# A change to a kernel

A Trainium2 kernel in raw Bass. Each change is traced through the code before it is run; then its result is given, and at the end why.

## The inputs

From the reference program:

~~~python
kernel_name = 'mk_xattn_seq_d2_seqx_r8_2d439c'
~~~

The reference program's inputs, by name, type and shape:

~~~text
x: float32 [8, 56, 256]
ctx_2048: float32 [8, 1500, 256]
mask_BxS2_bf1: bool [8, 1500]
L0_xattn_Wq: float32 [256, 256]
L0_xattn_Wk: float32 [256, 256]
L0_xattn_Wv: float32 [256, 256]
L0_xattn_Wo: float32 [256, 256]
L0_xattn_ln_gamma: float32 [256]
L0_xattn_ln_beta: float32 [256]
L0_xattn_gate: float32 [1]
L1_xattn_ln1_scale: float32 [256]
L1_xattn_ln1_offset: float32 [256]
L1_xattn_wq1: float32 [256, 2048]
L1_xattn_bq1: float32 [2048]
L1_xattn_wk1: float32 [256, 2048]
L1_xattn_bk1: float32 [2048]
L1_xattn_wv1: float32 [256, 2048]
L1_xattn_bv1: float32 [2048]
L1_xattn_wo1: float32 [2048, 256]
L1_xattn_bo1: float32 [256]
L1_xattn_bias_k1: float32 [1, 1, 16, 128]
L1_xattn_bias_v1: float32 [1, 1, 16, 128]
L1_xattn_ln2_scale: float32 [256]
L1_xattn_ln2_offset: float32 [256]
L1_xattn_wq2: float32 [256, 2048]
L1_xattn_bq2: float32 [2048]
L1_xattn_wk2: float32 [256, 2048]
L1_xattn_bk2: float32 [2048]
L1_xattn_wv2: float32 [256, 2048]
L1_xattn_bv2: float32 [2048]
L1_xattn_wo2: float32 [2048, 256]
L1_xattn_bo2: float32 [256]
L1_xattn_bias_k2: float32 [1, 1, 16, 128]
L1_xattn_bias_v2: float32 [1, 1, 16, 128]
L1_xattn_ln_mlp_scale: float32 [256]
L1_xattn_ln_mlp_offset: float32 [256]
L1_xattn_w_fc1: float32 [256, 1024]
L1_xattn_b_fc1: float32 [1024]
L1_xattn_w_fc2: float32 [1024, 256]
L1_xattn_b_fc2: float32 [256]
~~~

## The kernel

This version passes the check below. Parts that the changes do not touch are left out, as marked.

~~~python
from contextlib import ExitStack
import concourse.bass as bass
from concourse import mybir
F32 = mybir.dt.float32
F32R = mybir.dt.float32r
U8 = mybir.dt.uint8
ALU = mybir.AluOpType
ACT = mybir.ActivationFunctionType
AX = mybir.AxisListType
P = 128
B = 8
TQ = 56
D = 256
DH = D // P
S = 1500
H = 16
HD0 = D // H
K = 128
NQ = B * TQ
ROWS = H * TQ
TILES = ROWS // P
GT = B * TILES
CH = -(-S // P)
TAIL = S - (CH - 1) * P
SB = S // 3
GRP = CH // 3
F = 1024
EPS = 1e-5
QC = 2 * TQ
NS = 4
KC = S // CH
UNITS = (TILES + 1) // 2
NU = B * UNITS
GROUPS = [CH // 2 if u < UNITS - 1 else CH // GRP for u in range(UNITS)]
G_AT = [sum(GROUPS[:u]) for u in range(UNITS + 1)]
W = 2 * P
CW = 2 * D + 2
H_EARLY = (TILES - 3) * P // TQ
PAIRS = H // 2
PW = 2 * HD0
QR = 2 * TQ
K3 = 3 * PW + 1
SLOTS = PAIRS
K_AT = {0: (0, 0), 1: (1, 0), 2: (0, 1), 3: (1, 1), 4: (0, 2), 5: (1, 2)}
# ... lines 45 to 51 stand in the diff
GT0 = B * PAIRS
def build(nc, io):
    with ExitStack() as ctx:
        def sb(name, shape, dt=F32):
            return ctx.enter_context(nc.sbuf_tensor(name, shape, dt))
        def sem(name):
            return ctx.enter_context(nc.semaphore(name))
        ps = ctx.enter_context(nc.psum_tensor("ps", [P, 8, 512], F32))
        def at(t, off, *shape):
            n = 1
            for s in shape:
                n *= s
            v = t[:, off:off + n]
            if len(shape) == 2:
                v = v.rearrange("p (a b) -> p a b", b=shape[1])
            if len(shape) == 3:
                v = v.rearrange("p (a b c) -> p a b c", b=shape[1], c=shape[2])
            if len(shape) == 4:
                v = v.rearrange("p (a b c d) -> p a b c d", b=shape[1], c=shape[2], d=shape[3])
            return v
        xt = sb("xt", [P, DH, NQ])
        raw_t = sb("raw_t", [P, DH, S])
        raw = sb("raw", [P, CH, D])
        ct = sb("ct", [P, 2, DH, S], F32R)
        ident = sb("ident", [P, P])
        mean_w = sb("mean_w", [P, P])
        vec = sb("vec", [P, 64])
        gate_t = sb("gate_t", [P, 2])
        kc = sb("kc", [P, 2, 2, H])
        hb = sb("hb", [P, 4, H])
        bn = sb("bn", [P, CH, 6])
        mv = sb("mv", [P, 2, CH])
        mv_row = sb("mv_row", [CH, P])
        mhalf = sb("mhalf", [P, CH])
        with ExitStack() as first:
            def zb(name, shape, dt=F32):
                return first.enter_context(nc.sbuf_tensor(name, shape, dt))
            v3_0 = zb("v3_0", [P, CH * 2 * D + 2], F32R)
            wk_s = zb("wk_s", [P, DH, 2, D], F32R)
            wv_s = zb("wv_s", [P, DH, 2, D], F32R)
            khl = zb("khl", [P, DH, 2, S], F32R)
            k3 = zb("k3", [K3, PAIRS, S], F32R)
            v3_1 = zb("v3_1", [P, CH * 2 * D + 2], F32R)
            v3 = [v3_0, v3_1]
            prob0 = zb("prob0", [P, 2, CH * P])
            pt0 = zb("pt0", [P, CH, 2 * QR], F32R)
            q3 = zb("q3", [K3, PAIRS, QR], F32R)
            kst = zb("kst", [P, 2, 512])
            o_c = zb("o_c", [P, 4, NQ])
            ost = zb("ost", [2 * PW, QR])
            neg0 = zb("neg0", [QR, 2])
            rsum8 = zb("rsum8", [QR, 2, PAIRS])
            rinv8 = zb("rinv8", [QR, 2, PAIRS])
            ra = zb("ra", [QR, 2, 4, TQ])
            sel = zb("sel", [QR, 2, P])
            rowh = zb("rowh", [QR, 2])
            bsel = zb("bsel", [QR, TQ])
            rbc = zb("rbc", [P, 4, TQ])
# ... lines 110 to 150 left out
        mrow = ra[0:B * MC, 0, :, :].rearrange("k g q -> k (g q)")[:, 0:S // MC]
        mask_u8 = rbc[0:B * MC, :, :].rearrange("k g q -> k (g q)").bitcast(U8)[:, 0:S // MC]
# ... lines 153 to 180 left out
        names = (
# ... lines 182 to 189 left out
            "zch", "zcl", "zcv", "zkp", "zks", "zkh", "zkl", "zkv", "zvp", "zvh", "zvl",
            "zs", "zneg", "zexp", "ztr", "zph", "zpl", "zpv", "zoe", "zoc", "zrr", "zra", "zrb", "zre", "zon",
# ... lines 192 to 231 left out
        def qo_head(h):
            v = qo[:, :, :].rearrange("p e (b r) -> p e b r", b=B)
            return v[:, :, :, bass.ds(h * TQ, TQ)]
        def key_weights(i, h):
            e, b, at0 = (1, h % B, HPB * TQ * 2 * (h // B)) if i == 1 else (h // B, h % B, 0)
            at0 = ROWS * b + at0 + 3 * 64
            return qo[:, e, at0:at0 + D]
# ... lines 239 to 254 left out
        MAX_BANK = [7 if u < UNITS - 1 else 5 for u in range(UNITS)]
        def after(b, u, n=1):
# ... lines 257 to 265 left out
        def whole_batches(eng, slot, full, keys, plain):
            slot(0, 0, 0, full)
            def batch(b, n, kind, after):
                for t in range(1, SLOTS):
# ... lines 270 to 277 left out
            batch(6, 0, keys, plain)
            batch(7, 1, plain, None)
        @block.sync
        def _(sp):
# ... lines 282 to 305 left out
            def stack(b, p, fresh):
# ... lines 307 to 314 left out
                sp.dma_start(f(q3[0:K3 - 1, p, :]).rearrange("k (a q) -> k a q", q=TQ), src).then_inc(done, 16)
# ... lines 316 to 408 left out
            sp.wait_ge(s["zpv"], SLOTS * (B - 1))
# ... lines 410 to 414 left out
            for i in (1, 2):
# ... lines 416 to 432 left out
                for first, end, k in ((0, GT - 3, 0), (GT - 3, GT, 1)):
# ... lines 434 to 439 left out
                    for p0 in (0, 32, 64):
# ... lines 441 to 444 left out
                        else:
                            sp.dma_start(pb_f[p0 + H_EARLY:p0 + H, (B - 1) * TQ:NQ], src[H_EARLY:H, B - 1, :])\
# ... lines 447 to 466 left out
        def _(pool):
# ... lines 468 to 490 left out
            def keys(b, n, jc, j, done):
                v = slice(SB * j, SB * (j + 1))
                wait_apart(pool, s["zks"], 6 * b + n + 1)
# ... lines 494 to 499 left out
            def spread(b, n):
                pool.wait_ge(s["zrr"], b + 1)
                if not zero(b):
                    pool.wait_ge(s["zrb"], b)
                pool.tensor_tensor(ra[:, :, :, :],
                                   bsel[:, :].rearrange("k (a g q) -> k a g q", a=1, g=1).to_broadcast([QR, 2, 4, TQ]),
                                   rinv8[:, n, :].rearrange("k (g a o) -> k a g o", a=2, o=1)
                                   .to_broadcast([QR, 2, 4, TQ]), ALU.mult).then_inc(s["zra"], 1)
            def normalise(b):
                wait_apart(pool, s["zre"], b + 1)
                wait_apart(pool, s["zoc"], SLOTS * (b + 1))
                v = o_c[:, :, bass.ds(TQ * b, TQ)]
                pool.tensor_tensor(v, v, rbc[:, :, :], ALU.mult).then_inc(s["zon"], 1)
# ... lines 513 to 520 left out
            def slot(b, t, n, kind):
                if t in K_AT and kind != "plain":
# ... lines 523 to 525 left out
                if t == 2 and not zero(b):
                    spread(b - 1, 1 - n)
# ... lines 528 to 540 left out
                if kind == "plain" and t == 4:
                    pool.wait_ge(s["wo_hi"], 1)
                    low(wo_s[:, 1, :, :], wo_raw, wo_s[:, 0, :, :]).then_inc(s["wo_lo"], 1)
                if kind == "plain" and t in (2, 3, 5):
                    ct_low_next((2, 3, 5).index(t))
                if kind == "plain" and t in (5, 6):
                    weight_low("a", 1, t - 5)
                if kind == "plain" and t == SLOTS - 1:
                    spread(b, n)
# ... lines 550 to 569 left out
            whole_batches(pool, slot, "full", "keys", "plain")
# ... lines 571 to 627 left out
                for n in (0, 1):
                    extra_value(i, n)
                for n in range(2, H):
                    extra_value(i, n)
                    if n + 1 < H:
                        weight_low("o", i, n + 1)
                for n in range(NS - 1):
                    weight_low(*NEXT["o", i], n)
            norm(2)
            for n in range(NS - 1, F // P):
                weight_low("m", 0, n)
        def three(eng, out, w_hi, w_lo, x_hi, x_lo, start, stop):
            eng.matmul(out, w_hi, x_hi, start=start, stop=False, skip_group_check=True)
            eng.matmul(out, w_hi, x_lo, start=False, stop=False, skip_group_check=True)
            return eng.matmul(out, w_lo, x_hi, start=False, stop=stop, skip_group_check=True)
        @block.tensor
        def _(pe):
            drain(pe, 1)
            def turn_stats(b):
                pe.wait_ge(s["std_ready"], 2 * b + 2)
                pe.transpose(ps[0:CH, 7, 256:256 + P], mv[:, 1, :], ident[:, :]).then_inc(s["stat_t"], 1)
            pe.wait_ge(s["w0_lo"], 1)
            pe.wait_ge(s["x_lo"], 1)
            for jc in range(DH):
                for e in range(DH):
                    v = slice(P * jc, P * (jc + 1))
                    mm = three(pe, ps[:, jc, 0:NQ], wq_s[:, 0, e, v], wq_s[:, 1, e, v], xs[:, 0, e, :], xs[:, 1, e, :],
                               e == 0, e == DH - 1)
                mm.then_inc(s["q0"], 1)
                if jc == 0:
                    turn_stats(0)
            for n in (0, 1):
                pe.wait_ge(s["wg"], n + 1)
                for e in range(DH):
                    mm = pe.matmul(ps[:, 2 + n, 0:D], mean_w[:, :], w0[:, 1 + n, e, :], start=e == 0, stop=e == DH - 1)
                mm.then_inc(s["w_mean"], 1)
            pe.wait_ge(s["wz"], 1)
            pe.wait_ge(s["g0_in"], 32)
            for g in range(4):
                for e in range(DH):
                    mm = pe.matmul(ps[:, 4, g:g + 1], wvz[:, e, P * g:P * (g + 1)], V["b0"][:, e:e + 1], start=e == 0,
                                   stop=e == DH - 1)
            mm.then_inc(s["b0_sum"], 1)
            def keys(b, n, jc, j, bank):
                pe.wait_ge(s["zch"], 3 * b + j + 1)
                if zero(b):
                    pe.wait_ge(s["zcv" if j < 2 else "zcl"], (1, 2, 1)[j])
                else:
                    pe.wait_ge(s["zcl"], 3 * b + j - 1)
                v, w = slice(SB * j, SB * (j + 1)), slice(P * jc, P * (jc + 1))
                for e in range(DH):
# ... lines 679 to 685 stand in the diff
                    if V_NEEDS[n] == 3:
# ... lines 687 to 700 stand in the diff
                    pe.wait_ge(s["zexp"], g)
                for j in range(3):
                    mm = pe.matmul(ps[0:QR, j, 0:SB], q3[:, t, :], k3[:, t, SB * j:SB * (j + 1)], start=True, stop=True)
                mm.then_inc(s["zs"], 1)
            def transposes(g, t, k):
                if k == 0:
                    pe.wait_ge(s["zexp"], g + 1)
                if k == 0 and not zero(g):
                    pe.wait_ge(s["zpl"], 3 * g)
                if k == 2:
                    pe.wait_ge(s["zpl"], 3 * g + 1)
                for c in range(GRP * k, GRP * (k + 1)):
                    mm = pe.transpose(ps[:, 3 + k % 2, (c % GRP) * QR:(c % GRP) * QR + QR],
                                      prob0[0:QR, t % 2, c * P:(c + 1) * P], ident[0:QR, 0:QR])
                mm.then_inc(s["ztr"], 1)
            def weighted(b, t, g, n):
                if not isinstance(g, int) or g:
                    pe.wait_ge(s["zoc"], g)
                if t == 0:
                    pe.wait_ge(s["zvh"], 6 * (b + 1))
                    pe.wait_ge(s["zvl"], 6 * (b + 1))
                for c in range(CH):
                    m = P if c < CH - 1 else TAIL
                    if c % GRP == 0:
                        pe.wait_ge(s["zph"], 3 * g + c // GRP + 1)
                        pe.wait_ge(s["zpl"], 3 * g + c // GRP + 1)
                    v = 2 * D * c + 2 * PW * t
# ... lines 728 to 739 stand in the diff
                if not (kind == "plain" and t == SLOTS - 1):
                    scores(b if t < SLOTS - 1 else b + 1, (t + 1) % SLOTS, g + 1)
                if t or later:
                    transposes(g - 1, (t - 1) % SLOTS, 2)
                if t in K_AT and kind != "plain":
# ... lines 745 to 750 stand in the diff
                    weighted(b if t else b - 1, (t - 1) % SLOTS, g - 1, n if t else 1 - n)
                transposes(g, t, 0)
                transposes(g, t, 1)
# ... lines 754 to 772 stand in the diff
                    pe.wait_ge(s["zks"], n - 1)
                keys(0, n, *K_FIRST[n], (5, 3)[n % 2])
                if n == 1:
                    pe.wait_ge(s["stat_row"], 1)
                    turn_stats(1)
            pe.wait_ge(s["b0_ready"], 1)
            for n in range(6):
                if n >= 2:
                    pe.wait_ge(s["zvl"], n - 1)
                if n == 4:
                    scores(0, 0, 0)
                values(0, n, (6, 4)[n % 2])
            pe.wait_ge(s["zks"], 6)
            pe.wait_ge(s["zvl"], 6)
            whole_batches(pe, slot, "full", "keys", "plain")
            transposes(GT0 - 1, SLOTS - 1, 2)
            weighted(B - 1, SLOTS - 1, GT0 - 1, 1)
            pe.wait_ge(s["wo_hi"], 1)
            pe.wait_ge(s["wo_lo"], 1)
            for g in range(4):
                pe.wait_ge(s["os_hi"], g + 1)
                pe.wait_ge(s["os_lo"], g + 1)
                for e in range(DH):
                    v = slice(P * e, P * (e + 1))
                    mm = three(pe, ps[:, e, 0:NQ], wo_s[:, 0, g, v], wo_s[:, 1, g, v], o_s[:, 0, g, :], o_s[:, 1, g, :],
                               g == 0, g == 3)
            mm.then_inc(s["y_done"], 1)
            def scores(i, b, u, j):
                bc, q = (i - 1) * B + b, q_buf[u]
                for k in (0, 1):
                    v = slice(KC * (2 * j + k), KC * (2 * j + k + 1))
                    out = ps[0:KC, j, W * k:W * (k + 1)]
                    for e in range(DH):
                        if pair(u):
                            mm = three(pe, out, ct[:, 0, e, v], ct[:, 1, e, v], q[:, 0, e, :], q[:, 1, e, :], e == 0,
                                       e == DH - 1)
                        else:
                            pe.matmul(out, ct[:, 0, e, v], q[:, e, :, :].rearrange("p s r -> p (s r)"), start=e == 0,
                                      stop=False, skip_group_check=True)
                            mm = pe.matmul(out[:, 0:P], ct[:, 1, e, v], q[:, e, 0, :], start=False, stop=e == DH - 1,
                                           skip_group_check=True)
                mm.then_inc(s["scores"], 1)
            def all_scores(i, b, u, between):
                n, bc = units(i, b, u), (i - 1) * B + b
                pe.wait_ge(s["q_hi"], n + 1)
                pe.wait_ge(s["q_lo"], n + 1)
                for j in range(CH // 2):
                    pe.wait_ge(s["s_free"], CH // 2 * (n - 1) + j + 1)
                    if u == 0 and j == MAX_BANK[UNITS - 1]:
                        pe.wait_ge(s["m_ready"], n)
                    if u == 0 and j % 2 == 0:
# ... lines 824 to 828 left out
            def turn_max(i, b, u, o_before):
# ... lines 830 to 834 left out
                bank = MAX_BANK[u]
                for k in (0, 1):
                    mm = pe.transpose(ps[:, bank, KC * k:KC * (k + 1)], run[0:KC, P * k:P * (k + 1)], ident[0:KC, 0:KC])
# ... lines 838 to 843 left out
            def turn_output(i, b, u, t):
                bank = 6 + t
                pe.wait_ge(s["o_ready"], tiles(i, b, u) + t + 1)
                for e in range(DH):
                    mm = pe.transpose(ps[:, bank, e * P:(e + 1) * P], o_row[:, e * P:(e + 1) * P], ident[:, :])
                mm.then_inc(s["o_t"], 1)
            def weighted(i, b, u, t, chunks):
                bc, p, bank = (i - 1) * B + b, p_buf[u], 6 + t
                size, last = CH // GROUPS[u], t == (1 if pair(u) else 0)
                rows = slice(P * t, P * (t + 1))
                for c in chunks:
# ... lines 855 to 865 left out
                    pe.matmul(ps[:, bank, 0:D + 2], hi, cx[0:KC, c, 0:D + 2], start=c == 0, stop=False,
                              skip_group_check=True)
                    pe.matmul(ps[:, bank, 0:D], hi, cx[0:KC, c, D + 2:CW], start=False, stop=False,
                              skip_group_check=True)
                    mm = pe.matmul(ps[:, bank, 0:D + 2], lo, cx[0:KC, c, 0:D + 2], start=False, stop=c == CH - 1,
# ... lines 871 to 873 left out
                if CH - 1 in chunks:
# ... lines 875 to 932 left out
            def second_product(kind, i, n):
# ... lines 934 to 939 left out
                for e in range(DH):
                    bank = 3 + e + (2 * (n % 2) if kind == "a" else 0)
                    mm = three(pe, ps[:, bank, 0:NQ], w[:, 0, e * P:e * P + P], w[:, 1, e * P:e * P + P],
# ... lines 943 to 1049 left out
                second_product("m", 0, n)
        @block.scalar
        def _(act):
            drain(act, 1)
            def high(dst, src):
                return act.activation(dst, src, ACT.Copy)
            act.wait_ge(s["wq_in"], 16)
            high(wq_s[:, 0, :, :], w0[:, 0, :, :]).then_inc(s["wq_hi"], 1)
            act.wait_ge(s["x_in"], 16)
            high(xs[:, 0, :, :], xt[:, :, :]).then_inc(s["x_hi"], 1)
            def turn_stats(b):
                act.wait_ge(s["stat_t"], b + 1)
                act.activation(mv_row[:, :], ps[0:CH, 7, 256:256 + P], ACT.Copy).then_inc(s["stat_row"], 1)
                wait_apart(act, s["stat_row"], b + 1)
                act.dma_start(st_d, mv_row[:, :]).then_inc(s["stat_out"], 16)
            def spread_stats(b):
                wait_apart(act, s["stat_out"], 16 * (b + 1))
                dst = rs_first if zero(b) else rs_b
                act.dma_start(dst, st_d.rearrange("c p -> (c p)")[0:S].partition_broadcast(P)).then_inc(s["stat_in"], 16)
            turn_stats(0)
            spread_stats(0)
            for n, dst in enumerate((wk_s, wv_s)):
                act.wait_ge(s["w_centred"], n + 1)
                high(dst[:, :, 0, :], w0[:, 1 + n, :, :]).then_inc(s["w0_hi"], 1)
            for jc in range(DH):
                act.wait_ge(s["q0"], jc + 1)
                act.wait_ge(s["par_ready"], 1)
                for h in (0, 1):
                    act.activation(qn[:, jc, 0, h, :], ps[:, jc, 0:NQ], ACT.Copy, scale=par_s[:, h:h + 1])\
                        .then_inc(s["qn_hi"], 1)
            def ct_high(b, j):
                v = slice(SB * j, SB * (j + 1))
                if zero(b):
                    act.wait_ge(s["at_v" if j < 2 else "at_p"], (1, 2, 1)[j])
                else:
                    act.wait_ge(s["at_p"], 2 * b + 1)
                    act.wait_ge(s["zkp"], 6 * (b - 1) + (6 if isinstance(b, int) and b == 1 else 2 * (j + 1)))
                    act.wait_ge(s["zvp"], 6 * (b - 1) + V_FREES[j])
                high(ct[:, 0, :, v], raw_t[:, :, v]).then_inc(s["zch"], 1)
            def keys(b, n, bank):
                act.wait_ge(s["zkp"], 6 * b + n + 1)
                high(kst[:, n % 2, 0:SB], ps[:, bank, 0:SB]).then_inc(s["zks"], 1)
            def values(b, n, par, bank):
                act.wait_ge(s["zvp"], 6 * b + n + 1)
                dst = v3[par][:, 4 * D * n:4 * D * (n + 1)].rearrange("p (c h k i) -> p c h k i", c=2, h=H, k=2)
                src = ps[:, bank, :].rearrange("p (c h i) -> p c h i", c=2, h=H)
                high(dst[:, :, :, 0, :], src).then_inc(s["zvh"], 1)
            def softmax(n, t, g):
                wait_apart(act, s["zneg"], g + 1)
                act.activation(prob0[0:QR, t % 2, 0:S].rearrange("p (j t) -> p j t", j=3), ps[0:QR, 0:3, 0:SB], ACT.Exp,
                               bias=neg0[:, t % 2:t % 2 + 1], accum_out=rsum8[:, n, t:t + 1]).then_inc(s["zexp"], 1)
# ... lines 1101 to 1111 stand in the diff
                high(pt0[:, GRP * k:GRP * (k + 1), 0:QR],
                     ps[:, 3 + k % 2, 0:GRP * QR].rearrange("p (c q) -> p c q", q=QR)).then_inc(s["zph"], 1)
            def ct_high_next(j):
                act.wait_ge(s["rawt_in"], 16 * (B + 1))
                act.wait_ge(s["zkp"], 6 * B)
                act.wait_ge(s["zvp"], 6 * B)
                v = slice(SB * j, SB * (j + 1))
                high(ct[:, 0, :, v], raw_t[:, :, v]).then_inc(s["ct_hi"], 1)
            def weight_high(kind, i, n):
                base, slot = BASE[kind, i], n % NS
                act.wait_ge(s[f"w_in{slot}"], 32 * ((base + n) // NS + 1))
                if base + n >= NS:
                    act.wait_ge(s["m2"], base + n - NS + 1)
                high(w_s[:, 2 * slot, :], w_raw[:, slot, :]).then_inc(s["w_hi"], 1)
# ... lines 1126 to 1138 stand in the diff
                    keys(b + 1, u, 5)
                if kind == "full" and t == 4:
                    spread_stats(b + 2)
                if not (kind == "plain" and t == SLOTS - 1):
                    if t == SLOTS - 1 and later:
                        act.wait_ge(s["zrr"], b)
                    softmax(n if t < SLOTS - 1 else 1 - n, (t + 1) % SLOTS, g + 1)
                if t or later:
# ... lines 1147 to 1152 stand in the diff
                    if t == 6:
                        ct_high(b + 2, 0)
                        ct_high(b + 2, 1)
# ... lines 1156 to 1162 stand in the diff
                        act.wait_ge(s[f"k3_in{p}"], 80 * B)
                    high(wo_s[:, 0, :, :], wo_raw).then_inc(s["wo_hi"], 1)
                if kind == "plain" and t in (1, 2, 4):
                    ct_high_next((1, 2, 4).index(t))
# ... lines 1167 to 1173 stand in the diff
                ct_high(0, j)
            for n in range(6):
                if n >= 2:
                    act.wait_ge(s["zkl" if n % 2 == 0 else "zkv"], n // 2)
                keys(0, n, (5, 3)[n % 2])
                if n == 1:
                    turn_stats(1)
                if n == 3:
                    spread_stats(1)
            for n in range(6):
                if n == 4:
                    act.wait_ge(s["zero0"], 1)
                    softmax(0, 0, 0)
                values(0, n, 0, (6, 4)[n % 2])
            for j in range(3):
                ct_high(1, j)
            act.wait_ge(s["zkl"], 3)
            act.wait_ge(s["zkv"], 3)
            act.wait_ge(s["q3_out"], 16 * 3 * PAIRS)
            whole_batches(act, slot, "full", "keys", "plain")
            high_probs(GT0 - 1, 2)
            output(GT0 - 1)
            act.wait_ge(s["zon"], B)
            for g in range(4):
                act.activation(o_s[:, 0, g, :], o_c[:, g, :], ACT.Identity, bias=bias0[:, g:g + 1]).then_inc(s["os_hi"], 1)
            def q_back(h, done):
                dst = qo_head(h)[:, 0, :, :]
                act.wait_ge(s["m2"], done)
                act.activation(dst, ps[:, 3 + 2 * (h % 2), 0:NQ].rearrange("p (b q) -> p b q", b=B), ACT.Copy,
                               scale=SCALE).then_inc(s["qe_act"], 1)
            def split_ct(i, b, j):
                bc = (i - 1) * B + b
                if j == 0:
                    wait_apart(act, s["rawt_in"], 16 * (B + bc + 1))
                wait_apart(act, s["scores"], CH // 2 * units(i, b, 0) - 4 + 2 * j)
                v = slice(SB * j, SB * (j + 1))
                act.activation(ct[:, 0, :, v], raw_t[:, :, v], ACT.Copy).then_inc(s["ct_hi"], 1)
            def split_cx(i, b, k):
                bc = (i - 1) * B + b
                if k == 0:
                    wait_apart(act, s["raw_in"], 32 * B + 16 * (bc + 1))
                if not zero(b):
                    if k < 2:
                        wait_apart(act, s["pv_group"], parts(i, b, 0) - 2 + k + 1)
                    else:
                        wait_apart(act, s["pv"], tiles(i, b, 0))
                elif i > 1 and k == 0:
                    act.wait_ge(s["pv"], GT)
                v = slice(GRP * k, GRP * (k + 1))
                act.activation(cx[0:KC, v, 0:D], raw[0:KC, v, :], ACT.Copy).then_inc(s["cx_hi"], 1)
            def split_q(i, b, u):
# ... lines 1225 to 1229 left out
                act.activation(dst, src, ACT.Copy).then_inc(s["q_hi"], 1)
            def low_scores(i, b, u, j):
# ... lines 1232 to 1236 left out
                act.activation(dst, src, ACT.Copy).then_inc(s["b_out"], 1)
# ... lines 1238 to 1249 left out
            def high_probs(i, b, u, k):
# ... lines 1251 to 1260 left out
                act.activation(group(p_buf[u][:, 0, :, :], u, k), group(xp, u, k), ACT.Copy).then_inc(s["p_hi"], 1)
            def scale_output(i, b, u, t):
# ... lines 1263 to 1266 left out
                act.activation(o_row[:, :], ps[:, 6 + t, 0:D], ACT.Copy,
                               scale=rinv[:, bass.ds(TILES * b + 2 * u + t, 1)]).then_inc(s["o_ready"], 1)
            def turn_output(i, b, u, t):
                wait_apart(act, s["o_t"], tiles(i, b, u) + t + 1)
                act.activation(qo_tile(TILES * b + 2 * u + t), ps[:, 6 + t, 0:D].rearrange("p (e r) -> p e r", e=DH),
                               ACT.Copy).then_inc(s["o_back"], 1)
            def split_heads(i, n):
# ... lines 1274 to 1279 left out
                act.activation(oh[n % 2][:, 0, :].rearrange("p (e b q) -> p e b q", e=DH, b=B), qo_head(n), ACT.Copy)\
                    .then_inc(s["oh_hi"], 1)
            def attention(i):
# ... lines 1283 to 1288 left out
                def step(b, u, last):
                    end = last and not pair(u)
                    (nb, nu), before = after(b, u), after(b, u, -1)
                    later = after(b, u, 2)
                    if not pair(u) and not end:
                        split_q(i, *later)
# ... lines 1295 to 1306 left out
                    if pair(u) and not (last and not pair(nu)):
                        split_q(i, *later)
# ... lines 1309 to 1354 left out
            def queries(i):
                r = i - 1
                first_split("a", i, 0)
                for n in range(H):
                    if n + 1 < H:
                        first_split("a", i, n + 1)
                    if n == 4:
                        act.wait_ge(s["u_made"], i)
                        act.activation(u_hl[:, 0, :, :], ps[:, 7, 0:DH * H].rearrange("p (e h) -> p e h", e=DH),
                                       ACT.Copy).then_inc(s["u_hi"], 1)
# ... lines 1365 to 1404 left out
        def _(dve):
# ... lines 1406 to 1410 left out
            rows = ident[0:QR, 0:QR].rearrange("p (h q) -> p h q", h=2)
# ... lines 1412 to 1415 left out
            dve.memset(sel[:, :, :], 0.0).then_inc(s["consts"], 1)
            dve.wait_ge(s["consts"], 3)
            for a in (0, 1):
                dve.tensor_copy(sel[:, a, 64 * a:64 * (a + 1)].rearrange("k (h c) -> k h c", h=2),
                                rowh[:, :].rearrange("k (h c) -> k h c", c=1).to_broadcast([QR, 2, PW]))
            dve.tensor_scalar(q3[K3 - 1:K3, :, :], ident[K3 - 1:K3, 0:QR].rearrange("k (o q) -> k o q", o=1)
                              .to_broadcast([1, PAIRS, QR]), 0.0, 1.0, ALU.mult, ALU.add)
# ... lines 1423 to 1466 left out
            dve.wait_ge(s["b0_sum"], 1)
            dve.tensor_copy(bias0[:, :], ps[:, 4, 0:4]).then_inc(s["b0_ready"], 1)
            dve.wait_ge(s["stat_in"], 16)
            dve.wait_ge(s["rawt_in"], 16)
            for j in (0, 1):
                v = slice(SB * j, SB * (j + 1))
                dve.tensor_tensor(raw_t[:, :, v], raw_t[:, :, v], rs_first[:, v].rearrange("p (o t) -> p o t", o=1)
                                  .to_broadcast([P, DH, SB]), ALU.mult).then_inc(s["at_v"], 1)
            for j in (0, 1):
                v = slice(SB * j, SB * (j + 1))
                dve.wait_ge(s["zch"], j + 1)
                low(ct[:, 1, :, v], raw_t[:, :, v], ct[:, 0, :, v]).then_inc(s["zcv"], 1)
            for n in (1, 3, 5):
                jc, j = K_FIRST[n]
                v = slice(SB * j, SB * (j + 1))
                dve.wait_ge(s["zks"], n + 1)
                dve.tensor_copy(khl[:, jc, 0, v], kst[:, 1, 0:SB]).then_inc(s["zkw"], 1)
                dve.wait_ge(s["zkw"], n // 2 + 1)
                low(khl[:, jc, 1, v], kst[:, 1, 0:SB], khl[:, jc, 0, v]).then_inc(s["zkv"], 1)
            dve.wait_ge(s["w0_lo"], 3)
            dve.memset(prob0[:, :, S:CH * P], 0.0).then_inc(s["zero0"], 1)
            dve.wait_ge(s["const_dma"], 16 * N_CONST)
            dve.tensor_tensor(kc[:, :, 0, :], kc[:, :, 0, :], kc[:, :, 1, :], ALU.subtract).then_inc(s["dk_ready"], 1)
            def row_max(t, g):
                dve.wait_ge(s["zs"], g + 1)
                if not isinstance(g, int) or g >= 2:
                    dve.wait_ge(s["zexp"], g - 1)
                dve.tensor_reduce(neg0[:, t % 2:t % 2 + 1], ps[0:QR, 0:3, 0:SB], AX.XY, ALU.max, negate=True)\
                    .then_inc(s["zneg"], 1)
            def values(b, n, par, bank):
                dve.wait_ge(s["zvh"], 6 * b + n + 1)
                dst = v3[par][:, 4 * D * n:4 * D * (n + 1)].rearrange("p (c h k i) -> p c h k i", c=2, h=H, k=2)
                src = ps[:, bank, :].rearrange("p (c h i) -> p c h i", c=2, h=H)
                low(dst[:, :, :, 1, :], src, dst[:, :, :, 0, :]).then_inc(s["zvl"], 1)
            def low_probs(g, k):
                dve.wait_ge(s["zph"], 3 * g + k + 1)
                v = slice(GRP * k, GRP * (k + 1))
                low(pt0[:, v, QR:2 * QR], ps[:, 3 + k % 2, 0:GRP * QR].rearrange("p (c q) -> p c q", q=QR),
                    pt0[:, v, 0:QR]).then_inc(s["zpl"], 1)
            def collapse(b, t, g):
                wait_apart(dve, s["zoe"], g + 1)
                for h in (0, 1):
                    v = slice(TQ * h, TQ * (h + 1))
                    p0 = 64 * (t % 2) + PW * h
                    ins = dve.tensor_tensor(o_c[p0:p0 + PW, t // 2, bass.ds(TQ * b, TQ)], ps[PW * h:PW * (h + 1), 7, v],
                                            ost[PW * h:PW * (h + 1), v], ALU.add)
                ins.then_inc(s["zoc"], 1)
            def reciprocals(b, n):
                dve.wait_ge(s["zexp"], SLOTS * (b + 1))
                dve.reciprocal(rinv8[:, n, :], rsum8[:, n, :]).then_inc(s["zrr"], 1)
# ... lines 1517 to 1529 stand in the diff
                    load_stats(b + 2, 6 * (t - 1), 6 * t)
                if kind == "plain" and t == SLOTS - 1:
                    reciprocals(b, n)
                if t or later:
# ... lines 1534 to 1539 stand in the diff
                values(0, n, 0, (6, 4)[n % 2])
            whole_batches(dve, slot, "full", "keys", "plain")
            low_probs(GT0 - 1, 2)
            collapse(B - 1, SLOTS - 1, GT0 - 1)
            dve.wait_ge(s["b0_ready"], 1)
            for g in range(4):
                dve.wait_ge(s["os_hi"], g + 1)
                dve.scalar_tensor_tensor(out=o_s[:, 1, g, :], in0=o_c[:, g, :], scalar=bias0[:, g:g + 1],
                                         in1=f(o_s[:, 0, g, :]), op0=ALU.add, op1=ALU.subtract).then_inc(s["os_lo"], 1)
            dve.wait_ge(s["y_done"], 1)
            for e in range(DH):
                dve.scalar_tensor_tensor(out=xt[:, e, :], in0=ps[:, e, 0:NQ], scalar=gate_t[:, 1:2],
                                         in1=xt[:, e, :], op0=ALU.mult, op1=ALU.add).then_inc(s["x_ready"], 1)
            def q_back(h, done):
                dve.wait_ge(s["m2"], done)
                dve.tensor_scalar(qo_head(h)[:, 1, :, :],
                                  ps[:, 4 + 2 * (h % 2), 0:NQ].rearrange("p (b q) -> p b q", b=B),
                                  SCALE, None, ALU.mult).then_inc(s["qe_dve"], 1)
            def split_ct(i, b, j):
                v = slice(SB * j, SB * (j + 1))
                wait_apart(dve, s["ct_hi"], 3 * ((i - 1) * B + b) + j + 1)
                dve.tensor_tensor(ct[:, 1, :, v], raw_t[:, :, v], f(ct[:, 0, :, v]), ALU.subtract)\
                    .then_inc(s["ct_lo"], 1)
            def split_cx(i, b):
                wait_apart(dve, s["cx_hi"], 3 * ((i - 1) * B + b) + 3)
                v = slice(2 * GRP, CH)
                dve.tensor_tensor(cx[0:KC, v, D + 2:CW], raw[0:KC, v, :], f(cx[0:KC, v, 0:D]), ALU.subtract)\
                    .then_inc(s["cx_lo"], 1)
            def split_q(i, b, u):
                q, src = q_buf[u], qo_tile(TILES * b + 2 * u, 2 if pair(u) else 1)
                wait_apart(dve, s["q_hi"], units(i, b, u) + 1)
                hi, lo = (q[:, 0, :, :], q[:, 1, :, :]) if pair(u) else (q[:, :, 0, :], q[:, :, 1, :])
                dve.tensor_tensor(lo, src, f(hi), ALU.subtract).then_inc(s["q_lo"], 1)
            def running_max(i, b, u, order=range(CH // 2), between=None):
                n, steps = units(i, b, u), maxima(i, b, u)
                fold = 1 if zero(b) and u == 0 else CH // 2 - 2
                for m, j in enumerate(order):
                    if pair(u):
                        dve.wait_ge(s["scores"], CH // 2 * n + m + 1)
                        src = ps[0:KC, j, :]
                        if m == 0:
                            if not zero(n):
                                dve.wait_ge(s["max_t"], n)
                            dve.tensor_copy(run[0:KC, :], src).then_inc(s["run_step"], 1)
                        elif m <= fold:
                            dve.wait_ge(s["run_step"], steps + m)
                            dve.tensor_tensor(run[0:KC, :], src, run[0:KC, :], ALU.max).then_inc(s["run_step"], 1)
                            if m == fold:
                                dve.wait_ge(s["run_step"], steps + m + 1)
                                dve.tensor_tensor(run[0:KC, 0:W], run[0:KC, 0:W], run[0:KC, W:2 * W], ALU.max)\
                                    .then_inc(s["run_step"], 1)
# ... lines 1591 to 1627 left out
            def shift(i, b, u, between=None):
# ... lines 1629 to 1635 left out
                for k in range(GROUPS[u]):
                    chunks, rows = (2, W) if pair(u) else (GRP, P)
                    x = group(xp, u, k).rearrange("p (c r) -> p c r", r=rows)
                    m = m_b[0:KC, 0:rows].rearrange("p (c r) -> p c r", c=1).to_broadcast([KC, chunks, rows])
# ... lines 1640 to 1677 left out
            def attention(i):
# ... lines 1679 to 1681 left out
                def step(b, u, last):
                    end = last and not pair(u)
                    (nb, nu), before = after(b, u), after(b, u, -1)
                    later = after(b, u, 2)
# ... lines 1686 to 1700 left out
                    def beside_shift(k):
# ... lines 1702 to 1705 left out
                        if k == (2 if pair(nu) else 0) and pair(u) and not (last and u >= UNITS - 2):
                            split_q(i, *later)
                    running_max(i, nb, nu, between=beside_maxima)
                    if not pair(u):
                        split_q(i, *later)
# ... lines 1711 to 1807 left out
            def probs(i, k):
                v = slice(0, NQ) if k == 0 else slice((B - 1) * TQ, NQ)
# ... lines 1810 to 1842 left out
def kernel(**inputs):
# ... lines 1844 to 1890 left out
    io["q3_d"] = nc.dram_tensor("q_scratch", (PAIRS, K3 - 1, 2, B, TQ), F32).ap()
# ... lines 1892 to 1894 left out
    return np.ascontiguousarray(r.results[0]["out_yt"].T).reshape(B, TQ, D)
~~~

## The check

Each version is built for the chip and then run in the instruction-level simulator with its race detector on. The run must end, and the outputs must be finite and agree with the reference within bounds. A version can fail by a data race, a semaphore race, a deadlock, NaN or inf, wrong values, a read of memory that it has not written, or a refusal by the build. The simulator fills memory that was never written with NaN and refuses most reads of bytes that still belong to an earlier tile.

## Change 1, to the kernel above

~~~diff
--- before.py
+++ after.py
@@ -45,7 +45,10 @@
 K_N = {t: n for n, t in enumerate(sorted(K_AT))}
 K_FIRST = [(0, 0), (0, 1), (0, 2), (1, 0), (1, 1), (1, 2)]
 MC = 12
-V_AT = {0: 0, 1: 1, 2: 2, 3: 3, 6: 4, 7: 5}
+V_MID = {6: [(3, 0), (3, 1)], 7: [(4, 1)]}
+V_END = {0: [(0, 0)], 1: [(0, 1)], 2: [(1, 0)], 3: [(1, 1)], 4: [(2, 0)], 5: [(2, 1)], 6: [(4, 0)], 7: [(5, 0), (5, 1)]}
+V_BANK = [6, 6, 6, 6, 5, 6]
+V_SPLIT = {2: 0, 4: 1, 6: 2, 7: 3, 0: 5}
 V_NEEDS = [1, 2, 2, 3, 3, 3]
 V_FREES = [2, 4, 6]
 HPB = P // PW
@@ -679,7 +682,7 @@
                     mm = three(pe, ps[:, bank, 0:SB], wk_s[:, e, 0, w], wk_s[:, e, 1, w], ct[:, 0, e, v], ct[:, 1, e, v],
                                e == 0, e == DH - 1)
                 mm.then_inc(s["zkp"], 1)
-            def values(b, n, bank):
+            def values(b, n, bank, chunks=(0, 1)):
                 pe.wait_ge(s["zch"], 3 * b + V_NEEDS[n])
                 if zero(b):
                     pe.wait_ge(s["zcv"], min(V_NEEDS[n], 2))
@@ -687,14 +690,15 @@
                         pe.wait_ge(s["zcl"], 1)
                 else:
                     pe.wait_ge(s["zcl"], 3 * b + V_NEEDS[n] - 2)
-                for k in (0, 1):
+                for k in chunks:
                     c = 2 * n + k
                     m = P if c < CH - 1 else TAIL
                     v = slice(P * c, P * c + m)
                     for e in range(DH):
                         mm = three(pe, ps[0:m, bank, D * k:D * (k + 1)], ct[:, 0, e, v], ct[:, 1, e, v],
                                    wv_s[:, e, 0, :], wv_s[:, e, 1, :], e == 0, e == DH - 1)
-                mm.then_inc(s["zvp"], 1)
+                if 1 in chunks:
+                    mm.then_inc(s["zvp"], 1)
             def scores(b, t, g):
                 pe.wait_ge(s[f"k3_in{t}"], 80 * (b + 1))
                 if not isinstance(g, int) or g:
@@ -728,12 +732,19 @@
                     mm = pe.matmul(ps[0:2 * PW + 2, 7, 0:2 * QR], v3[n][0:m, v:v + 2 * PW + 2], pt0[0:m, c, :],
                                    start=c == 0, stop=c == CH - 1)
                 mm.then_inc(s["zpv"], 1)
-            def spread(b, bank):
+            def spread(b, bank, at0):
                 pe.wait_ge(s["zra"], b + 1)
                 for a in (0, 1):
-                    mm = pe.matmul(ps[:, bank, 0:4 * TQ], sel[:, a, :], ra[:, a, :, :].rearrange("k g q -> k (g q)"),
+                    mm = pe.matmul(ps[:, bank, at0:at0 + 4 * TQ], sel[:, a, :], ra[:, a, :, :].rearrange("k g q -> k (g q)"),
                                    start=a == 0, stop=a == 1)
                 mm.then_inc(s["zrb"], 1)
+            def pieces(b, chunks):
+                for u, k in chunks:
+                    if k == 0 and V_BANK[u] == 5:
+                        pe.wait_ge(s["zks"], 6 * (b + 2))
+                    if k == 0 and V_BANK[u] == 6:
+                        pe.wait_ge(s["zvl"], 6 * (b + 1) + (u if u < 5 else 4))
+                    values(b + 1, u, V_BANK[u], (k,))
             def slot(b, t, n, kind):
                 g = SLOTS * b + t
                 later = not zero(b)
@@ -745,6 +756,8 @@
                     u = K_N[t]
                     pe.wait_ge(s["zks"], 6 * (b + 1) + u)
                     keys(b + 1, u, *K_AT[t], 5)
+                if kind != "plain":
+                    pieces(b, V_MID.get(t, ()))
                 if t or later:
                     if t == 4 and kind == "full":
                         pe.wait_ge(s["stat_row"], b + 3)
@@ -754,19 +767,13 @@
                 if t == 3 and kind == "full":
                     pe.wait_ge(s["zoc"], g)
                     turn_stats(b + 2)
-                if t in V_AT and kind != "plain":
-                    u = V_AT[t]
-                    pe.wait_ge(s["zvl"], 6 * (b + 1) + u)
-                    if t == 6 and later:
-                        pe.wait_ge(s["zre"], b)
-                    values(b + 1, u, 6)
+                if kind != "plain":
+                    pieces(b, V_END[t])
                 if t == 4 and later:
-                    if kind != "plain":
-                        pe.wait_ge(s["zvl"], 6 * (b + 1) + 4)
-                    spread(b - 1, 6)
+                    spread(b - 1, 7, 2 * QR)
                 if kind == "plain" and t == SLOTS - 1:
                     pe.wait_ge(s["zks"], 6 * B)
-                    spread(b, 5)
+                    spread(b, 5, 0)
             pe.wait_ge(s["w0_lo"], 3)
             for n in range(6):
                 if n >= 2:
@@ -1101,11 +1108,11 @@
             def output(g):
                 act.wait_ge(s["zpv"], g + 1)
                 act.activation(ost[:, :], ps[0:2 * PW, 7, QR:2 * QR], ACT.Copy).then_inc(s["zoe"], 1)
-            def spread(b, bank):
+            def spread(b, bank, at0):
                 act.wait_ge(s["zrb"], b + 1)
                 if not zero(b):
                     act.wait_ge(s["zon"], b)
-                act.activation(rbc[:, :, :], ps[:, bank, 0:4 * TQ].rearrange("p (g q) -> p g q", g=4), ACT.Copy)\
+                act.activation(rbc[:, :, :], ps[:, bank, at0:at0 + 4 * TQ].rearrange("p (g q) -> p g q", g=4), ACT.Copy)\
                     .then_inc(s["zre"], 1)
             def high_probs(g, k):
                 act.wait_ge(s["ztr"], 3 * g + k + 1)
@@ -1126,13 +1133,13 @@
             def slot(b, t, n, kind):
                 g = SLOTS * b + t
                 later = not zero(b)
-                u_last = V_AT.get((t - 1) % SLOTS)
+                u_last = V_SPLIT.get(t)
                 if t or later:
                     high_probs(g - 1, 2)
                 if u_last is not None and (t or later) and not (kind == "plain" and t):
                     if u_last == 0 and later:
                         act.wait_ge(s["zpv"], SLOTS * b)
-                    values(b + 1 if t else b, u_last, 1 - n if t else n, 6)
+                    values(b + 1 if t else b, u_last, 1 - n if t else n, V_BANK[u_last])
                 if t in K_AT and kind != "plain":
                     u = K_N[t]
                     act.wait_ge(s["zkl"], 6 * (b + 1) + u - 4)
@@ -1147,6 +1154,8 @@
                     output(g - 1)
                 high_probs(g, 0)
                 high_probs(g, 1)
+                if t == SLOTS - 1 and kind != "plain":
+                    values(b + 1, 4, 1 - n, V_BANK[4])
                 if kind == "full":
                     if t == 3:
                         turn_stats(b + 2)
@@ -1156,7 +1165,7 @@
                     if t == 7:
                         ct_high(b + 2, 2)
                 if t == 5 and later:
-                    spread(b - 1, 6)
+                    spread(b - 1, 7, 2 * QR)
                 if kind == "plain" and t == 3:
                     act.wait_ge(s["wo_in"], 16 * 8)
                     for p in range(PAIRS):
@@ -1167,7 +1176,7 @@
                 if kind == "plain" and t >= 5:
                     weight_high("a", 1, t - 5)
                 if kind == "plain" and t == SLOTS - 1:
-                    spread(b, 5)
+                    spread(b, 5, 0)
             act.wait_ge(s["const_dma"], 16 * N_CONST)
             act.activation(gate_t[:, 1:2], gate_t[:, 0:1], ACT.Tanh)
             for j in range(3):
@@ -1517,13 +1526,13 @@
             def slot(b, t, n, kind):
                 g = SLOTS * b + t
                 later = not zero(b)
-                u_last = V_AT.get((t - 1) % SLOTS)
+                u_last = V_SPLIT.get(t)
                 if not (kind == "plain" and t == SLOTS - 1):
                     row_max((t + 1) % SLOTS, g + 1)
                 if t or later:
                     low_probs(g - 1, 2)
                 if u_last is not None and (t or later) and not (kind == "plain" and t):
-                    values(b + 1 if t else b, u_last, 1 - n if t else n, 6)
+                    values(b + 1 if t else b, u_last, 1 - n if t else n, V_BANK[u_last])
                 if t == 0 and later:
                     reciprocals(b - 1, 1 - n)
                 if kind == "full" and t in (1, 2):
@@ -1534,6 +1543,8 @@
                     collapse(b if t else b - 1, (t - 1) % SLOTS, g - 1)
                 low_probs(g, 0)
                 low_probs(g, 1)
+                if t == SLOTS - 1 and kind != "plain":
+                    values(b + 1, 4, 1 - n, V_BANK[4])
             for n in range(6):
                 if n == 4:
                     row_max(0, 0)
~~~

### Trace

1. The diff in order.
- Constants: `V_AT` goes; `V_MID`, `V_END`, `V_BANK = [6,6,6,6,5,6]` and `V_SPLIT` arrive. Unit 4 of the values moves from bank 6 to bank 5.
- PE `values`: takes `chunks`; `zvp` rises only with chunk 1.
- PE `spread`: takes `at0`. New `pieces` waits on `zks` (bank 5) or `zvl` (bank 6).
- PE `slot`: `pieces` in the middle and at the end. The slot 4 spread moves from bank 6 to bank 7, columns 224 to 447. The waits on `zre` and on `zvl` +4 go.
- ACT: `spread` reads at `at0`; values are split by `V_SPLIT`; unit 4 is split at the end of slot 7.
- DVE: the same split schedule.

2. Are all units made once and in order?
- Ends of slots 0 and 1 give (0,0),(0,1); 2 and 3 give (1,0),(1,1); 4 and 5 give (2,0),(2,1).
- Slot 6 gives (3,0),(3,1) mid and (4,0) at the end. Slot 7 gives (4,1) mid, then (5,0),(5,1).
- All twelve chunks appear. `zvp` rises six times per batch, in unit order.
- `V_END[t]` has keys 0 to 7, so no lookup fails.

3. Do split halves damage one another through the PSUM bits? Chunk 0 fills columns 0..255 and ends its group at `e == DH - 1` before chunk 1 opens with start. A start clears bits and not data, so the finished half stays. Between (2,0) and (2,1) nothing else writes bank 6, since the spread has left it. No wrong values here.

4. Can the new schedule deadlock?
- Slot 2 end (1,0) waits `zvl` ≥ 6(b+1)+1. ACT and DVE split unit 0 in slot 2 after `high_probs(g-1,2)` and `low_probs(g-1,2)`, which need only the PE's transposes earlier in slot 2.
- Slot 6 mid waits `zvl` +3: unit 2, complete at PE slot 5, is split in slot 6. It is fed by transposes issued before the mid pieces.
- Slot 7 end, unit 5, waits +4: unit 3 is split in slot 7.
- Slot 0 of the next batch waits for six units per batch: unit 5 is split in slot 0.
- ACT `ct_high(b + 2, 2)` in slot 7 waits `zvp` for all six, which the PE reaches without needing that ACT instruction.
No cycle in the printed lines.

5. Bank 5, entering: (4,0) waits `zks` ≥ 6(b+2). That is all six key units of b+1 read by ACT, the only reader of the key products in bank 5. This direction closes.

6. Bank 5, leaving: who holds the next batch's first keys until unit 4 has been read?
- Take b=0, slot 7. PE makes (4,1), later (5,0),(5,1) after `zvl` ≥ 6+4, which covers units 0 to 3 of batch 1 only.
- ACT reads bank 5 by `values(b + 1, 4, 1 - n, V_BANK[4])` after `high_probs(g, 1)`. DVE reads it after that ACT read and after `low_probs(g, 1)`, raising `zvl` to 11.
- PE at b=1, t=0, g=8: `scores(1,1,9)` waits `zexp` ≥ 9. `softmax` for g=8 ran in ACT slot 7 before the unit 4 read.
- `transposes(7,7,2)` waits `zpl` ≥ 3·7+1 = 22, which is `low_probs(7,0)`, before DVE's unit 4 read.
- Then `pe.wait_ge(s["zks"], 6 * (b + 1) + u)` is `zks` ≥ 12, old. `keys(2,0,0,0,5)` waits `zch` ≥ 7, made by ACT's `ct_high(2,0)` in slot 6, and `zcl` ≥ 5, raised on Pool in lines left out.
- It then writes bank 5, columns 0..499, where unit 4 lies. No printed wait demands `zvl` ≥ 11 or ACT's unit 4 `zvh`. The old code had no values in bank 5. The left-out `zcl` and `k3_in1` producers would have to depend on DVE's unit 4 for an order, and nothing printed suggests it. This looks like a write over bytes still being read.

7. Bank 7: is the moved spread ordered against readers of bank 7? Take b=1, t=4, g=12.
- PE: `weighted(1,3,11,...)` writes columns 0..223 after `zoc` ≥ 11, so collapses 0 to 10 are done. It raises `zpv` to 12.
- `transposes(12,4,0)` waits `zexp` ≥ 13 and `zpl` ≥ 36. The latter is `low_probs(11,2)`, which DVE runs before `collapse` in slot 4.
- `pieces(1, [(2,0)])` waits `zvl` ≥ 14: unit 1, split by DVE in slot 4, again before `collapse`.
- `spread(0, 7, 224)` waits `zra` ≥ 1, which Pool raises from slot 2, then writes bank 7 on all 128 partitions.
- Readers: ACT `output(11)` waits `zpv` ≥ 12 and reads bank 7, columns 112..223. DVE `collapse` reads columns 0..111 after `zoe` ≥ 12 and raises `zoc` to 12.
- No wait before the spread demands `zoe` or `zoc` ≥ 12. The PE write and those reads share the bank and quadrants 0 to 2 with nothing between them. The Trainium skill's PSUM page says two engines on one bank and quadrant collide even at disjoint columns. By contrast `turn_stats` in slot 3 has `pe.wait_ge(s["zoc"], g)` first.

8. Do statistics columns 256..383 clash with the spread at 224..447? PE waits `stat_row` ≥ b+3 in slot 4, so ACT's copy is finished. Bytes are safe.

9. ACT's read of the spread, slot 5, against later `weighted` writes.
- The slot 5 `weighted` completes before `output(g-1)`, which precedes the read on ACT.
- In slot 6 of a full batch, the mid pieces wait `zvl` +3, which follows ACT's slot 6 unit 2 split, hence that read.
- In the plain batch b=7 there are no pieces. `weighted` in slot 6 starts on `zoc` ≥ 61 and `zph` ≥ 3·61+1, both met before ACT's `spread` at the end of slot 5. A second bank 7 overlap is open there.

10. Is `v3` overwritten too early? Unit 0 goes to `1 - n` in slot 2 with `zpv` ≥ 8b, covering batch b-1's last weighted product. Closed.

11. Operands: 224+224 = 448 columns fit the 512 of bank 7, and ACT's view has 4·56 of them. All legal.

12. Weighing. Step 6 is met first, at batch 1 slot 0, on the same bytes. Step 7 is fully visible: a PE write into bank 7 beside ACT and DVE reads with no semaphore. Both are unordered accesses; counts balance and nothing points to a hang or to wrong arithmetic. The forecast is a data race reported by the detector.

Verdict before the run: it fails with a data race (chance of passing: 8 in 100).

### Result

The version failed with a data race.

~~~text
PsumBankConflict: PSUM bank conflict (core 0): PE WRITE(ps) and the earlier Activation READ(ps) both use PSUM bank 5, partitions 0-31, and nothing orders them: the earlier instruction is Activation instruction #88 and engine PE is only synchronized with Activation instructions through #86.
Prior Instruction I-18795 : ACT Activation wait:S[zvp]>=11 out=[dt.float32r@v3_1_set+4096:[[6146, 128], [32, 32], [1, 16]]] in=[dt.float32@ps_set+2560:[[4096, 128], [1, 512]], 0, 1, 0] func=ActivationFunctionType.Copy  update:S[zvh]++1
Current Instruction I-3541 :  PE Matmult wait:S[zcl]>=5 out=[dt.float32@ps_set+2560:[[4096, 128], [1, 500]]] in=[dt.float32r@ct_set:[[6000, 128], [1, 500]], dt.float32r@wk_s_set:[[1024, 128], [1, 128]]] start_tensor_calc=True stop_tensor_calc=False tile_size=(128, 128) tile_position=(0, 0) 
~~~

## Trying a fix

Step 6: Activation #88 (`zvp` ≥ 11) is unit 4's read of bank 5; PE's `zcl` ≥ 5 matmul is `keys(2, 0, 0, 0, 5)`. PE must await `zvl` ≥ 6b+5. Bank 7 needs `zoc` before PE's spread (step 7) and before ACT's spread read, and `zre` before slot 6's `weighted` (step 9).

~~~diff
--- before.py
+++ after.py
@@ -756,4 +756,6 @@
                     u = K_N[t]
                     pe.wait_ge(s["zks"], 6 * (b + 1) + u)
+                    if t == 0:
+                        pe.wait_ge(s["zvl"], 6 * b + 5)
                     keys(b + 1, u, *K_AT[t], 5)
                 if kind != "plain":
@@ -762,4 +764,6 @@
                     if t == 4 and kind == "full":
                         pe.wait_ge(s["stat_row"], b + 3)
+                    if t == 6 and later:
+                        pe.wait_ge(s["zre"], b)
                     weighted(b if t else b - 1, (t - 1) % SLOTS, g - 1, n if t else 1 - n)
                 transposes(g, t, 0)
@@ -771,4 +775,5 @@
                     pieces(b, V_END[t])
                 if t == 4 and later:
+                    pe.wait_ge(s["zoc"], g)
                     spread(b - 1, 7, 2 * QR)
                 if kind == "plain" and t == SLOTS - 1:
@@ -1166,4 +1171,5 @@
                         ct_high(b + 2, 2)
                 if t == 5 and later:
+                    act.wait_ge(s["zoc"], g)
                     spread(b - 1, 7, 2 * QR)
                 if kind == "plain" and t == 3:
~~~

DVE's unit 4 split follows ACT's, so `zvl` ≥ 11 orders both reads before the keys at b=1. In slots 4 and 5, `zoc` ≥ g covers the last collapse, which needs only earlier work; `zre` ≥ b is raised in slot 5. No added wait closes a cycle in printed lines. The remaining risk is another bank conflict or a dependency in left-out Pool or DMA lines, which seems small. Chance of passing: 85 in 100.

The patched version passed the check.

The pass confirms that the four waits together satisfy the check without a deadlock; the patched version was not run on a chip. The patch cures the reported fault and keeps the new schedule, with units split over slots. It gives up PE's freedom to run ahead of DVE there, and in slot 5 Activation now waits for DVE's `collapse`. The `zre` wait adds an order only in the plain batch: elsewhere the slot 6 pieces already wait on `zvl` before `weighted`, as step 9 found. No run tested the three bank 7 waits alone, so their need rests on the printed order and the bank rule, which also covers Activation's spread read beside DVE's `collapse`, a pair that no step of the trace names.

## Why change 1 failed

The deciding rule is the message's bank rule, and the Trainium skill's PSUM page agrees: overlap in one bank and quadrant raises `PSUM_COLLISION` and corrupts reads. Before the change every unit inside the slots used bank 6 behind a `zvl` wait, so `zks` was enough for the keys in bank 5. A chip is exposed whenever timing overlaps the two, and a PE write that lands first destroys unit 4.

The trace in hindsight. The forecast was right, and step 6 decided it. Its doubt over Pool's left-out `zcl` producers, and over `k3_in1`, is settled for this pair by the message.

Step 7 has one false detail: "share the bank and quadrants 0 to 2". The readers use `ps[0:2 * PW, 7, ...]` and `ps[PW * h:PW * (h + 1), 7, v]`. `PW` is 32, so they touch partitions 0 to 63, quadrants 0 and 1. The unordered access in step 7 still follows from the printed waits, as does the plain-batch overlap in step 9. No run reported either; the patched version orders both.

To carry over. When a product moves into a PSUM bank that another product already uses, check both handovers, within a batch and across its boundary: the new writer against the old readers, and the old writer's next trip against every new reader. Check also the reads of two different engines in one bank and quadrant against each other.
